# Reworked tile retention and reuse schedule: wider keep band, free-list slots, paired column uses

A Trainium2 kernel in raw Bass, reviewed for correctness before it was run.

## The reference

~~~python
import numpy as np
import jax
import jax.numpy as jnp
def _softmax(x, axis=-1):
    return jax.nn.softmax(x, axis=axis)
def _gelu(x):
    return jax.nn.gelu(x, approximate=True)
def _silu(x):
    return jax.nn.silu(x)
def _sigmoid(x):
    return jax.nn.sigmoid(x)
def _layernorm(x, axis=-1, eps=1e-05):
    m = jnp.mean(x, axis=axis, keepdims=True)
    v = jnp.var(x, axis=axis, keepdims=True)
    return (x - m) / jnp.sqrt(v + eps)
def _scatter_add(tgt, idx, src, axis=0):
    return tgt.at[idx].add(src)
def _segment_sum(src, seg, n):
    return jax.ops.segment_sum(src, seg, n)
kernel_name = 'mk_adj_preln_d1_adj_r2_1d6a3f'
def setup_inputs(seed: int=0):
    np.random.seed(seed)
    _w = jnp.asarray
    def _rec_inputs():
        import jax
        import jax.numpy as jnp
        _gk = jax.random.key(seed)
        x = 0.0002141 + 1 * jax.random.normal(jax.random.fold_in(_gk, 1), (8192, 64), jnp.float32)
        _a = jax.random.bernoulli(jax.random.fold_in(_gk, 2), 0.000976562, (8192, 8192))
        _a = jnp.logical_or(_a, jnp.eye(8192, dtype=bool))
        _af = _a.astype(jnp.float32)
        _af = _af * jax.random.uniform(jax.random.fold_in(_gk, 3), (8192, 8192), jnp.float32, 0.05, 1)
        adj = _af
        return (x, adj)
    x, adj = _rec_inputs()
    def _L0_gnn_setup():
        import jax, jax.numpy as jnp
        import numpy as np
        N = 6144
        D_IN = 64
        D_OUT = 64
        BN_EPS = 1e-05
        LEAKY_SLOPE = 0.01
        def _normalize_adj(A):
            n = A.shape[0]
            idx = jnp.arange(n)
            A = A.at[idx, idx].add(1.0)
            d = jax.lax.rsqrt(A.sum(axis=1))
            return d[:, None] * A * d[None, :]
        key = jax.random.key(seed)
        k_h, k_w, k_b, k_a = jax.random.split(key, 4)
        H = jax.random.normal(k_h, (N, D_IN), dtype=jnp.float32)
        W = jax.random.normal(k_w, (D_IN, D_OUT), dtype=jnp.float32) * (1.0 / np.sqrt(D_IN))
        b = jax.random.normal(k_b, (D_OUT,), dtype=jnp.float32) * 0.01
        gamma = jnp.ones((D_OUT,), dtype=jnp.float32)
        beta = jnp.zeros((D_OUT,), dtype=jnp.float32)
        A = jax.random.uniform(k_a, (N, N), dtype=jnp.float32)
        return {'H': H, 'W': W, 'b': b, 'gamma': gamma, 'beta': beta, 'A': A}
    _L0_gnn_all = _L0_gnn_setup()
    _L0_gnn_in = {k: v for k, v in _L0_gnn_all.items() if k in ('W', 'b', 'gamma', 'beta')}
    del _L0_gnn_all
    return {'x': x, 'adj': adj, 'L0_gnn_W': _L0_gnn_in['W'], 'L0_gnn_b': _L0_gnn_in['b'], 'L0_gnn_gamma': _L0_gnn_in['gamma'], 'L0_gnn_beta': _L0_gnn_in['beta']}
def reference(x, adj, L0_gnn_W, L0_gnn_b, L0_gnn_gamma, L0_gnn_beta):
    import jax
    import jax.numpy as jnp
    def _L0_gnn_ref(H, W, b, gamma, beta, A):
        import jax, jax.numpy as jnp
        import numpy as np
        N = 6144
        D_IN = 64
        D_OUT = 64
        BN_EPS = 1e-05
        LEAKY_SLOPE = 0.01
        def _normalize_adj(A):
            n = A.shape[0]
            idx = jnp.arange(n)
            A = A.at[idx, idx].add(1.0)
            d = jax.lax.rsqrt(A.sum(axis=1))
            return d[:, None] * A * d[None, :]
        A_hat = _normalize_adj(A)
        X = H @ W + b
        out = A_hat @ X
        mean = out.mean(axis=0)
        var = out.var(axis=0)
        out = (out - mean) * jax.lax.rsqrt(var + BN_EPS) * gamma + beta
        return jax.nn.leaky_relu(out, negative_slope=LEAKY_SLOPE)
    h = jnp.maximum(_layernorm(x, axis=-1), 0.0)
    x = x + _L0_gnn_ref(h, L0_gnn_W, L0_gnn_b, L0_gnn_gamma, L0_gnn_beta, adj)
    return x
_drawn_inputs = setup_inputs
def setup_inputs(seed=0):
    import zlib
    import numpy as np
    out = dict(_drawn_inputs(seed))
    spreads = {'L0_gnn_gamma': (1.0, 0.2), 'L0_gnn_beta': (0.0, 0.1)}
    factors = {'L0_gnn_b': 22.399}
    for name, (base, spread) in spreads.items():
        noise = np.random.default_rng([zlib.crc32(name.encode()), seed]).standard_normal(out[name].shape)
        drawn = base * np.exp(spread * noise) if base else spread * noise
        out[name] = jnp.asarray(drawn.astype(out[name].dtype))
    for name, factor in factors.items():
        out[name] = (out[name] * factor).astype(out[name].dtype)
    return out
~~~

## The kernel before

This version passed the check below.

~~~python
from contextlib import ExitStack
import concourse.bass as bass
from concourse import mybir
P = 128
N = 8192
F = 64
TS = 512
G = N // TS
RB = TS // P
RING = 4
DEPTH = 5
LAG = DEPTH - 1
BAND = 3
PARTS = 4
POOL_PRICE = 5.5
N_KEEP = (BAND + 1) * BAND
EARLY = {8: (0, 1), 9: (2, 3)}
EARLY_TO = 8
LAST_ROWS = (0, 12, 1, 13, 2, 14, 3, 4, 5, 6, 7, 8, 9, 10, 11)
CH = 8
CB = N // P // CH
LN_EPS = 1e-5
BN_EPS = 1e-5
SLOPE = 0.01
def make_schedule():
    steps, uses, loads, chains = [], [], [], []
    count = dict(ring=0, v=0, a=0, p=0)
    arrived = {}
    kept = {}
    busy = dict(v=0.0, a=0.0, p=0.0)
    def load(g, c, again=False):
        if c == g:
            place = ("diag", 0)
        elif not again and 0 < c - g <= BAND:
            place = ("keep", (g % (BAND + 1)) * BAND + c - g - 1)
        else:
            place = ("ring", count["ring"] % RING)
            count["ring"] += 1
        arrived[place] = arrived.get(place, 0) + 1
        loads.append(dict(g=g, c=c, place=place, nth=arrived[place], sum=None, use=None))
        if place[0] != "ring":
            kept[(g, c)] = loads[-1]
        return loads[-1]
    def new_chain(acc):
        chains.append(dict(acc=acc, uses=[]))
        return chains[-1]
    def add_use(ld, chain):
        u = dict(g=ld["g"], c=ld["c"], chain=chain, load=ld, m=len(uses))
        uses.append(u)
        chain["uses"].append(u)
        ld["use"] = u
        busy["v"] += 2.4
        busy["a"] += 1.9
        busy["p"] += 1.1
        return u
    def summed(ld):
        price = dict(v=2.4, a=2.45, p=POOL_PRICE)
        for e in busy:
            busy[e] *= 0.9
        by = "v" if ld["c"] == ld["g"] else min(price, key=lambda e: busy[e] + price[e])
        busy[by] += price[by]
        g = ld["g"]
        if by == "p":
            ld["opens"] = g not in pooled
            pooled[g] = pooled.get(g, 0) + 1
            count[by] += PARTS - ld["opens"]
        else:
            count[by] += 1 if by == "v" else RB
            ld["col"] = columns[g]
            columns[g] += 1
        ld["sum"] = (by, count[by])
    columns, pooled = [0] * G, {}
    row_chain = {}
    for g in range(G):
        row_chain[g] = new_chain(g % 2)
        lower, upper = list(range(g)), list(range(g + 1 + BAND, G)) + list(range(g + 1, min(g + 1 + BAND, G)))
        order = []
        while lower or upper:
            if len(lower) * (G - 1 - g) >= len(upper) * g and lower:
                order.append(lower.pop(0))
            else:
                order.append(upper.pop(0))
        extra = []
        if g >= 1:
            extra.append((g - 1, g - 1, False, row_chain[g - 1]))
        if g >= BAND + 1:
            chain = new_chain((g - 1) % 2)
            r = g - 1 - BAND
            extra += [(r, c, False, chain) for c in range(r + 1, r + 1 + BAND)]
        for r in EARLY.get(g, ()):
            chain = new_chain((g - 1) % 2)
            extra += [(r, c, True, chain) for c in range(r + 1 + BAND, EARLY_TO)]
        first = min(2, g - 1)
        gap = max(1, (G - 1 - BAND - first) // (len(extra) + 1))
        lowers = since = 0
        def do_extra():
            r, c, again, chain = extra.pop(0)
            ld = load(r, c, True) if again else kept[(r, c)]
            steps.append(dict(kind="use", g=r, c=c, load=ld, use=add_use(ld, chain)))
        for c in order:
            started = lowers > first or (lowers == first and c < g)
            if extra and started and (since % gap == 0 or c == g - 1 and extra[0][0:2] == (g - 1, g - 1)):
                do_extra()
            since += started
            while 0 < c - g <= BAND and any(r == g - 1 - BAND for r, *_ in extra):
                do_extra()
            ld = load(g, c)
            u = None
            if c < g:
                u = add_use(ld, row_chain[g])
                lowers += 1
            summed(ld)
            steps.append(dict(kind="tile", g=g, c=c, load=ld, use=u))
        while extra:
            do_extra()
        ld = load(g, g)
        summed(ld)
        steps.append(dict(kind="diag", g=g, c=g, load=ld, use=None, columns=columns[g], pooled=g in pooled,
                          sums_a=count["a"], sums_p=count["p"]))
    for step, then in zip(steps, steps[1:] + [None]):
        own = [step["load"]] if step["kind"] == "tile" else []
        step["sums"] = step.get("sums", []) + own
        if own and step["use"] is None and then and then["use"]:
            step["sums"], then["sums"] = [], step["sums"]
    acc = 0
    for n, g in enumerate(LAST_ROWS):
        chain = new_chain(acc)
        acc = 1 - acc
        start = (EARLY_TO if g < EARLY_TO - BAND - 1 else g + 1 + BAND) if g < G - 1 - BAND else g + 1
        for i, c in enumerate(range(start, G)):
            if n == 0 and i == 2:
                ld = kept[(G - 1, G - 1)]
                steps.append(dict(kind="use", g=G - 1, c=G - 1, load=ld, sums=[], use=add_use(ld, row_chain[G - 1])))
            ld = kept[(g, c)] if c - g <= BAND else load(g, c, True)
            steps.append(dict(kind="use", g=g, c=c, load=ld, sums=[], use=add_use(ld, chain)))
    chains.sort(key=lambda ch: ch["uses"][-1]["m"])
    rows = [ch["uses"][0]["g"] for ch in chains]
    finals = 0
    for k, ch in enumerate(chains):
        ch["k"], ch["g"] = k, rows[k]
        ch["opens"] = rows[k] not in rows[:k]
        ch["final"] = finals if rows[k] not in rows[k + 1:] else None
        finals += ch["final"] is not None
        begins = ch["uses"][0]["m"]
        before = [o["k"] for o in chains[:k] if o["acc"] == ch["acc"]]
        assert all(chains[o]["uses"][-1]["m"] < begins for o in before)
        ch["after"] = max(before, default=None)
    assert finals == G and len(uses) == G * G
    return steps, uses, loads, chains
def layer_kernel(nc, x, adj, w, b, gamma, beta, consts, out):
    fp32, fp32r = mybir.dt.float32, mybir.dt.float32r
    ACT, ALU, AX = mybir.ActivationFunctionType, mybir.AluOpType, mybir.AxisListType
    steps, uses, loads, chains = make_schedule()
    close_at = {}
    for ch in chains:
        for stage in range(1, 4):
            close_at.setdefault(ch["uses"][-1]["m"] + stage, []).append((stage, ch))
    n_uses = len(uses)
    adj_t = adj.rearrange("(g r p) (c k) -> g c p r k", p=P, r=RB, k=TS)
    x_t = x.rearrange("(n p) f -> p n f", p=P)
    out_t = out.rearrange("(n p) f -> p n f", p=P)
    NB = N // P
    with ExitStack() as ctx:
        def sb(name, shape, dt=fp32):
            return ctx.enter_context(nc.sbuf_tensor(name, shape, dt))
        def sem(name):
            return ctx.enter_context(nc.semaphore(name))
        ring = sb("ring", [P, RING, RB, TS])
        diag = sb("diag", [P, RB, TS])
        keep = sb("keep", [P, N_KEEP, RB, TS])
        y = sb("y", [P, NB, F])
        z = sb("z", [P, NB * F])
        hi = sb("hi", [P, DEPTH, TS], fp32r)
        lo = sb("lo", [P, DEPTH, TS], fp32r)
        ysplit = sb("ysplit", [P, 2, RB, 2 * F], fp32r)
        closed = sb("closed", [P, TS])
        cst = sb("cst", [P, 2 * P + F])
        ident, half, fold = cst[:, 0:P], cst[:, P:2 * P], cst[:, 2 * P:2 * P + F]
        w2 = sb("w2", [P, 2 * F])
        bias = sb("bias", [P, F])
        gam, bet = sb("gam", [P, 1]), sb("bet", [P, 1])
        junk = sb("junk", [P, 2, TS], mybir.dt.bfloat16)
        rowsum = sb("rowsum", [P, 2, RB, G + 1])
        folded_rows = sb("folded_rows", [P, 2, RB, TS // PARTS])
        deg = sb("deg", [P, G, RB])
        dinv = sb("dinv", [P, G, RB])
        power = sb("power", [P, CB])
        mean, var, rstd = sb("mean", [P, CB]), sb("var", [P, CB]), sb("rstd", [P, CB])
        xc = keep[:, N_KEEP - 1, 0].rearrange("p (b f) -> p b f", f=F)
        sq = keep[:, N_KEEP - 1, 1].rearrange("p (b f) -> p b f", f=F)
        stats = sb("stats", [P, G, 6])
        mv = sb("mv", [P, 2])
        fin = sb("fin", [P, 8])
        tail_x = keep[:, 0:2].rearrange("p a r k -> p (a r k)")
        tail_o = keep[:, 2:4].rearrange("p a r k -> p (a r k)")
        h_t = keep[:, N_KEEP - 1, 2]
        tp = [ctx.enter_context(nc.psum_tensor(f"tp{j}", [P, TS], fp32)) for j in range(DEPTH)]
        acc = [ctx.enter_context(nc.psum_tensor(f"acc{j}", [P, TS], fp32)) for j in range(2)]
        m0 = ctx.enter_context(nc.psum_tensor("m0", [P, TS], fp32))
        def tile(place):
            kind, n = place
            return diag[:] if kind == "diag" else (ring if kind == "ring" else keep)[:, n]
        ring_in = [sem(f"ring_in{s}") for s in range(RING)]
        keep_in = [sem(f"keep_in{s}") for s in range(N_KEEP)]
        diag_in = sem("diag_in")
        x_in, small_in, const_in, w_in = sem("x_in"), sem("small_in"), sem("const_in"), sem("w_in")
        w_zero = sem("w_zero")
        sums = {e: sem(f"sums_{e}") for e in "vap"}
        diag_ready = sem("diag_ready")
        tp_ready, hi_ready, lo_ready = sem("tp_ready"), sem("hi_ready"), sem("lo_ready")
        used = sem("used")
        y_hi, y_lo = sem("y_hi"), sem("y_lo")
        chain_done = sem("chain_done")
        evacuated, folded, combined = sem("evacuated"), sem("folded"), sem("combined")
        scaled, z_tp, z_stat, z_copied = sem("scaled"), sem("z_tp"), sem("z_stat"), sem("z_copied")
        deg_ready, dinv_ready, y_ready = sem("deg_ready"), sem("dinv_ready"), sem("y_ready")
        v_step, p_step = sem("v_step"), sem("p_step")
        power_set = sem("power_set")
        xc_ready, sq_ready, var_ready, rstd_ready = sem("xc_ready"), sem("sq_ready"), sem("var_ready"), sem("rstd_ready")
        h_ready, ht_tp, ht_ready, x_mm, x_ready = sem("h_ready"), sem("ht_tp"), sem("ht_ready"), sem("x_mm"), sem("x_ready")
        xl_in = sem("xl_in")
        mv_ready, mean_mm, q_ready, var_mm, bnv_ready, bnr_ready, ab_ready = (
            sem(n) for n in ("mv_ready", "mean_mm", "q_ready", "var_mm", "bnv_ready", "bnr_ready", "ab_ready"))
        affine, act_done, out_tp, out_ready, out_st = sem("affine"), sem("act_done"), sem("out_tp"), sem("out_ready"), sem("out_st")
        def wait_load(eng, ld):
            kind, n = ld["place"]
            eng.wait_ge(diag_in if kind == "diag" else (ring_in if kind == "ring" else keep_in)[n], 16 * ld["nth"])
        def in_turn(step, by, part_of_use, part_of_sum):
            parts = [(ld, r) for ld in step["sums"] if ld["sum"][0] == by for r in range(RB)]
            slots = RB if step["use"] else 1
            for j in range(slots):
                for ld, r in parts[len(parts) * j // slots:len(parts) * (j + 1) // slots]:
                    part_of_sum(ld, r)
                if step["use"]:
                    part_of_use(step["use"]["m"], j)
        def prologue(n, stage):
            n -= stage
            return n // 4 if 0 <= n < 4 * CH and n % 4 == 0 else None
        block = ctx.enter_context(nc.Block())
        @block.sync
        def _(sp):
            sp.dma_start(z[:], x_t).then_inc(x_in, 16)
            last = {}
            for ld in loads:
                before = last.get(ld["place"])
                if before is not None:
                    if before["sum"]:
                        sp.wait_ge(sums[before["sum"][0]], before["sum"][1])
                    if before["use"]:
                        sp.wait_ge(tp_ready, RB * (before["use"]["m"] + 1))
                kind, n = ld["place"]
                s = diag_in if kind == "diag" else (ring_in if kind == "ring" else keep_in)[n]
                sp.dma_start(tile(ld["place"]), adj_t[ld["g"], ld["c"]]).then_inc(s, 16)
                last[ld["place"]] = ld
            sp.wait_ge(tp_ready, RB * (1 + max(u["m"] for u in uses if u["load"]["place"][0] == "keep")))
            sp.dma_start(tail_x, x_t).then_inc(xl_in, 16)
            for t in range(CH):
                sp.wait_ge(out_ready, t + 1)
                sp.dma_start(out_t[:, CB * t:CB * (t + 1), :],
                             tail_o[:, CB * F * t:CB * F * (t + 1)]).then_inc(out_st, 16)
            sp.wait_ge(out_st, 16 * CH)
        @block.gpsimd
        def _(pool):
            nc.gpsimd.memset(power[:], -0.5).then_inc(power_set, 1)
            pool.wait_ge(power_set, 1)
            seen_groups = [0]
            def scale_group(g):
                pool.wait_ge(deg_ready, g + 1)
                nc.gpsimd.tensor_tensor(dinv[:, g], deg[:, g], power[:, 0:RB], ALU.pow).then_inc(dinv_ready, 1)
                pool.wait_ge(dinv_ready, g + 1)
                pool.wait_ge(x_ready, g // 2 + 1)
                rows = y[:, RB * g:RB * (g + 1), :]
                nc.gpsimd.tensor_tensor(rows, rows, dinv[:, g].unsqueeze(2).to_broadcast([P, RB, F]),
                                        ALU.mult).then_inc(y_ready, 1)
                pool.wait_ge(y_ready, g + 1)
            def fold_rows(ld):
                wait_load(pool, ld)
                done = ld["sum"][1] - (PARTS - ld["opens"])
                if ld["opens"] and ld["g"] >= 2:
                    pool.wait_ge(deg_ready, ld["g"] - 1)
                to, t = folded_rows[:, ld["g"] % 2], tile(ld["place"])
                part = [t[:, :, TS // PARTS * i:TS // PARTS * (i + 1)] for i in range(PARTS)]
                for i in range(ld["opens"], PARTS):
                    if done:
                        pool.wait_ge(sums["p"], done)
                    first = ld["opens"] and i == 1
                    nc.gpsimd.tensor_tensor(to, part[0] if first else to, part[i], ALU.add).then_inc(sums["p"], 1)
                    done += 1
            for n, step in enumerate(steps):
                u = step["use"]
                if u is not None:
                    m, c = u["m"], u["c"]
                    if c == u["g"]:
                        scale_group(c)
                    if m >= 2:
                        pool.wait_ge(used, RB * (m - 1))
                    rows = y[:, RB * c:RB * (c + 1), :]
                    s = ysplit[:, m % 2]
                    nc.gpsimd.tensor_scalar(s[:, :, 0:F], rows, 1.0, 0.0, ALU.mult, ALU.add).then_inc(y_hi, 1)
                    pool.wait_ge(y_hi, m + 1)
                    nc.gpsimd.tensor_tensor(s[:, :, F:2 * F], rows, s[:, :, 0:F].bitcast(fp32),
                                            ALU.subtract).then_inc(y_lo, 1)
                for ld in step["sums"]:
                    if ld["sum"][0] == "p":
                        fold_rows(ld)
                t = prologue(n, 1)
                if t is not None:
                    pool.wait_ge(var_ready, t + 1)
                    nc.gpsimd.tensor_tensor(rstd[:], var[:], power[:], ALU.pow).then_inc(rstd_ready, 1)
            pool.wait_ge(bnv_ready, 1)
            nc.gpsimd.tensor_tensor(fin[:, 3:4], fin[:, 2:3], power[:, 0:1], ALU.pow).then_inc(bnr_ready, 1)
        @block.tensor
        def _(pe):
            def transposes(u, j):
                v = RB * u["m"] + j
                if j == 0:
                    if u["load"]["place"][0] == "diag":
                        pe.wait_ge(diag_ready, u["g"] + 1)
                    else:
                        wait_load(pe, u["load"])
                if v >= DEPTH:
                    pe.wait_ge(lo_ready, v - DEPTH + 1)
                for r in range(RB):
                    last = nc.tensor.transpose(tp[v % DEPTH][:, P * r:P * (r + 1)],
                                               tile(u["load"]["place"])[:, r, P * j:P * (j + 1)], ident)
                last.then_inc(tp_ready, 1)
            def products(u, j):
                m, ch = u["m"], u["chain"]
                first, last = u is ch["uses"][0], u is ch["uses"][-1]
                bank = acc[ch["acc"]][:]
                v = RB * m + j
                if j == 0:
                    pe.wait_ge(y_lo, m + 1)
                    if first and ch["after"] is not None:
                        pe.wait_ge(evacuated, ch["after"] + 1)
                pe.wait_ge(hi_ready, v + 1)
                nc.tensor.matmul(bank, ysplit[:, m % 2, j, :], hi[:, v % DEPTH, :],
                                 start=first and j == 0, stop=False)
                pe.wait_ge(lo_ready, v + 1)
                nc.tensor.matmul(bank, ysplit[:, m % 2, j, :], lo[:, v % DEPTH, :],
                                 start=False, stop=last and j == RB - 1).then_inc(used, 1)
            def close(stage, ch):
                k, g, f = ch["k"], ch["g"], ch["final"]
                if stage == 2:
                    pe.wait_ge(evacuated, k + 1)
                    if k >= 1:
                        pe.wait_ge(combined, k)
                        if before := [o["final"] for o in chains[:k] if o["final"] is not None]:
                            pe.wait_ge(z_copied, before[-1] + 1)
                    else:
                        pe.wait_ge(x_ready, CH)
                    for r in range(RB):
                        last = nc.tensor.matmul(m0[:, F * r:F * (r + 1)], closed[:, P * r:P * (r + 1)], fold,
                                                start=True, stop=True)
                    last.then_inc(folded, 1)
                if stage == 3 and f is not None:
                    pe.wait_ge(scaled, f + 1)
                    for r in range(2):
                        last = nc.tensor.transpose(m0[:, P * r:P * (r + 1)],
                                                   z[:, 2 * P * g + P * r:2 * P * g + P * (r + 1)], ident)
                    last.then_inc(z_tp, 1)
            pe.wait_ge(const_in, 16)
            u_done = 0
            for n, step in enumerate(steps):
                t = prologue(n, 3)
                if t is not None:
                    pe.wait_ge(h_ready, t + 1)
                    if t >= 1:
                        pe.wait_ge(x_ready, t)
                    for r in range(RB):
                        last = nc.tensor.transpose(m0[:, P * r:P * (r + 1)],
                                                   xc[:, 2 * r:2 * r + 2, :].rearrange("p b f -> p (b f)"), ident)
                    last.then_inc(ht_tp, 1)
                t = prologue(n, 4)
                if t is not None:
                    if t == 0:
                        pe.wait_ge(w_in, 32)
                    pe.wait_ge(ht_ready, t + 1)
                    for r in range(RB):
                        last = nc.tensor.matmul(m0[:, P * r:P * (r + 1)], h_t[:, P * r:P * (r + 1)], w2[:],
                                                start=True, stop=True)
                    last.then_inc(x_mm, 1)
                u = step["use"]
                if u is None:
                    continue
                for j in range(RB):
                    transposes(u, j)
                    v = RB * u["m"] + j - LAG
                    if v >= 0:
                        products(uses[v // RB], v % RB)
                for stage, ch in close_at.get(u["m"], ()):
                    close(stage, ch)
            for v in range(RB * n_uses - LAG, RB * n_uses):
                products(uses[v // RB], v % RB)
            for m in range(n_uses, n_uses + 3):
                for stage, ch in close_at.get(m, ()):
                    close(stage, ch)
            pe.wait_ge(mv_ready, 1)
            pe.wait_ge(z_copied, G)
            nc.tensor.matmul(m0[:, 0:1], half, mv[:, 0:1], start=True, stop=True).then_inc(mean_mm, 1)
            pe.wait_ge(q_ready, 1)
            nc.tensor.matmul(m0[:, 0:1], half, fin[:, 1:2], start=True, stop=True).then_inc(var_mm, 1)
            for t in range(CH):
                pe.wait_ge(act_done, t + 1)
                if t >= DEPTH:
                    pe.wait_ge(out_ready, t - DEPTH + 1)
                for r in range(RB):
                    at = CB * F * t + P * r
                    last = nc.tensor.transpose(tp[t % DEPTH][:, P * r:P * (r + 1)], z[:, at:at + P], ident)
                last.then_inc(out_tp, 1)
        @block.scalar
        def _(act):
            act.dma_start(cst[:], consts).then_inc(const_in, 16)
            act.wait_ge(w_zero, 1)
            act.dma_start(w2[0:F, 0:F], w).then_inc(w_in, 16)
            act.dma_start(w2[F:P, F:P], w).then_inc(w_in, 16)
            act.dma_start(bias[:], b.unsqueeze(0).to_broadcast([P, F])).then_inc(small_in, 16)
            for s, v in ((gam, gamma), (bet, beta)):
                for half_at in (0, F):
                    act.dma_start(s[half_at:half_at + F, :], v.unsqueeze(1)).then_inc(small_in, 16)
            def close(stage, ch):
                k, g, f = ch["k"], ch["g"], ch["final"]
                if stage == 1:
                    act.wait_ge(used, RB * (ch["uses"][-1]["m"] + 1))
                    if k >= 1:
                        act.wait_ge(folded, k)
                    nc.scalar.activation(closed[:], acc[ch["acc"]][:], ACT.Copy).then_inc(evacuated, 1)
                if stage == 3 and f is not None:
                    act.wait_ge(z_stat, f + 1)
                    nc.scalar.activation(z[:, 2 * P * g:2 * P * (g + 1)], m0[:, 0:2 * P],
                                         ACT.Copy).then_inc(z_copied, 1)
            def round_hi(m, j):
                v = RB * m + j
                act.wait_ge(tp_ready, v + 1)
                if v >= DEPTH:
                    act.wait_ge(used, v - DEPTH + 1)
                nc.scalar.activation(hi[:, v % DEPTH, :], tp[v % DEPTH][:], ACT.Copy).then_inc(hi_ready, 1)
            def sum_rows(ld, r):
                g, c = ld["g"], ld["col"]
                if r == 0:
                    wait_load(act, ld)
                    if g >= 2:
                        act.wait_ge(deg_ready, g - 1)
                done = ld["sum"][1] - RB + r
                if done >= 2:
                    act.wait_ge(sums["a"], done - 1)
                nc.scalar.activation(junk[:, r % 2, :], tile(ld["place"])[:, r, :], ACT.Copy,
                                           accum_out=rowsum[:, g % 2, r, c:c + 1]).then_inc(sums["a"], 1)
            for n, step in enumerate(steps):
                u = step["use"]
                in_turn(step, "a", round_hi, sum_rows)
                t = prologue(n, 0)
                if t is not None:
                    act.wait_ge(xc_ready, t + 1)
                    nc.scalar.activation(sq, xc, ACT.Square).then_inc(sq_ready, 1)
                t = prologue(n, 3)
                if t is not None:
                    act.wait_ge(ht_tp, t + 1)
                    if t >= 1:
                        act.wait_ge(x_mm, t)
                    nc.scalar.activation(h_t, m0[:], ACT.Copy).then_inc(ht_ready, 1)
                if u is not None:
                    for stage, ch in close_at.get(u["m"], ()):
                        close(stage, ch)
            for m in range(n_uses, n_uses + 3):
                for stage, ch in close_at.get(m, ()):
                    close(stage, ch)
            act.wait_ge(ab_ready, 1)
            for t in range(CH):
                part = z[:, CB * F * t:CB * F * (t + 1)]
                nc.scalar.activation(part, part, ACT.Identity, bias=fin[:, 6:7],
                                     scale=fin[:, 5:6]).then_inc(affine, 1)
        @block.vector
        def _(dve):
            nc.vector.memset(w2[:], 0.0).then_inc(w_zero, 1)
            own = [0]
            def link(ins):
                own[0] += 1
                ins.then_inc(v_step, 1)
                dve.wait_ge(v_step, own[0])
            def close(stage, ch):
                k, g, f = ch["k"], ch["g"], ch["final"]
                zg = z[:, 2 * P * g:2 * P * (g + 1)]
                if stage == 2:
                    dve.wait_ge(folded, k + 1)
                    rows = zg.rearrange("p (r f) -> p r f", f=F)
                    new = m0[:, 0:2 * P].rearrange("p (r f) -> p r f", f=F)
                    if ch["opens"]:
                        ins = nc.vector.tensor_copy(zg, m0[:, 0:2 * P])
                    else:
                        ins = nc.vector.tensor_tensor(rows, new, rows, ALU.add)
                    ins.then_inc(combined, 1)
                    if f is not None:
                        dve.wait_ge(combined, k + 1)
                        dve.wait_ge(dinv_ready, g + 1)
                        nc.vector.tensor_tensor(rows, rows, dinv[:, g].unsqueeze(2).to_broadcast([P, RB, F]),
                                                ALU.mult).then_inc(scaled, 1)
                if stage == 3 and f is not None:
                    dve.wait_ge(z_tp, f + 1)
                    nc.vector.bn_stats(stats[:, f, :], m0[:, 0:2 * P]).then_inc(z_stat, 1)
            def take_lo(m, j):
                v = RB * m + j
                dve.wait_ge(hi_ready, v + 1)
                if v >= DEPTH:
                    dve.wait_ge(used, v - DEPTH + 1)
                nc.vector.tensor_tensor(lo[:, v % DEPTH, :], tp[v % DEPTH][:], hi[:, v % DEPTH, :].bitcast(fp32),
                                        ALU.subtract).then_inc(lo_ready, 1)
            def sum_rows(ld, r):
                if r == 0:
                    wait_load(dve, ld)
                at = rowsum[:, ld["g"] % 2, r, ld["col"]:ld["col"] + 1]
                ins = nc.vector.tensor_reduce(at, tile(ld["place"])[:, r, :], AX.X, ALU.add)
                if r == RB - 1:
                    ins.then_inc(sums["v"], 1)
            for n, step in enumerate(steps):
                u, g, c = step["use"], step["g"], step["c"]
                in_turn(step, "v", take_lo, sum_rows)
                if step["kind"] == "diag":
                    wait_load(dve, step["load"])
                    for r in range(RB):
                        at = diag[:, r, P * r:P * (r + 1)]
                        last = nc.vector.tensor_tensor(at, at, ident, ALU.add)
                    last.then_inc(diag_ready, 1)
                    dve.wait_ge(diag_ready, g + 1)
                    sums_at, columns = rowsum[:, g % 2], step["columns"]
                    nc.vector.tensor_reduce(sums_at[:, :, columns - 1:columns], diag[:], AX.X,
                                            ALU.add).then_inc(sums["v"], 1)
                    dve.wait_ge(sums["v"], step["load"]["sum"][1])
                    dve.wait_ge(sums["a"], step["sums_a"])
                    if step["pooled"]:
                        dve.wait_ge(sums["p"], step["sums_p"])
                        link(nc.vector.tensor_reduce(sums_at[:, :, columns:columns + 1], folded_rows[:, g % 2],
                                                     AX.X, ALU.add))
                        columns += 1
                    nc.vector.tensor_reduce(deg[:, g].unsqueeze(2), sums_at[:, :, 0:columns], AX.X,
                                            ALU.add).then_inc(deg_ready, 1)
                t = prologue(n, 0)
                if t is not None:
                    xs = z[:, CB * F * t:CB * F * (t + 1)].rearrange("p (b f) -> p b f", f=F)
                    if t == 0:
                        dve.wait_ge(x_in, 16)
                        dve.wait_ge(const_in, 16)
                        dve.wait_ge(small_in, 80)
                    else:
                        dve.wait_ge(ht_tp, t)
                    link(nc.vector.tensor_reduce(mean[:].unsqueeze(2), xs, AX.X, ALU.add))
                    link(nc.vector.tensor_scalar(mean[:], mean[:], 1.0 / F, None, ALU.mult))
                    nc.vector.tensor_tensor(xc, xs, mean[:].unsqueeze(2).to_broadcast([P, CB, F]),
                                            ALU.subtract).then_inc(xc_ready, 1)
                t = prologue(n, 1)
                if t is not None:
                    dve.wait_ge(sq_ready, t + 1)
                    link(nc.vector.tensor_reduce(var[:].unsqueeze(2), sq, AX.X, ALU.add))
                    nc.vector.tensor_scalar(var[:], var[:], 1.0 / F, LN_EPS, ALU.mult, ALU.add).then_inc(var_ready, 1)
                t = prologue(n, 2)
                if t is not None:
                    dve.wait_ge(rstd_ready, t + 1)
                    link(nc.vector.tensor_scalar(xc, xc, 0.0, None, ALU.max))
                    nc.vector.tensor_tensor(xc, xc, rstd[:].unsqueeze(2).to_broadcast([P, CB, F]),
                                            ALU.mult).then_inc(h_ready, 1)
                t = prologue(n, 5)
                if t is not None:
                    dve.wait_ge(x_mm, t + 1)
                    nc.vector.tensor_tensor(y[:, CB * t:CB * (t + 1), :],
                                            m0[:].rearrange("p (b f) -> p b f", f=F),
                                            bias[:].unsqueeze(1).to_broadcast([P, CB, F]), ALU.add).then_inc(x_ready, 1)
                if u is not None:
                    for stage, ch in close_at.get(u["m"], ()):
                        close(stage, ch)
            for m in range(n_uses, n_uses + 3):
                for stage, ch in close_at.get(m, ()):
                    close(stage, ch)
            dve.wait_ge(z_stat, G)
            nc.vector.bn_aggr(mv[:], stats[:].rearrange("p g s -> p (g s)")).then_inc(mv_ready, 1)
            dve.wait_ge(mean_mm, 1)
            dve.wait_ge(mv_ready, 1)
            link(nc.vector.tensor_copy(fin[:, 4:5], m0[:, 0:1]))
            link(nc.vector.tensor_tensor(fin[:, 0:1], mv[:, 0:1], fin[:, 4:5], ALU.subtract))
            link(nc.vector.tensor_tensor(fin[:, 1:2], fin[:, 0:1], fin[:, 0:1], ALU.mult))
            nc.vector.tensor_tensor(fin[:, 1:2], fin[:, 1:2], mv[:, 1:2], ALU.add).then_inc(q_ready, 1)
            dve.wait_ge(var_mm, 1)
            nc.vector.tensor_scalar(fin[:, 2:3], m0[:, 0:1], BN_EPS, None, ALU.add).then_inc(bnv_ready, 1)
            dve.wait_ge(bnr_ready, 1)
            link(nc.vector.tensor_tensor(fin[:, 5:6], fin[:, 3:4], gam[:], ALU.mult))
            link(nc.vector.tensor_tensor(fin[:, 7:8], fin[:, 4:5], fin[:, 5:6], ALU.mult))
            nc.vector.tensor_tensor(fin[:, 6:7], bet[:], fin[:, 7:8], ALU.subtract).then_inc(ab_ready, 1)
            def leaky(t):
                dve.wait_ge(affine, t + 1)
                part = z[:, CB * F * t:CB * F * (t + 1)]
                nc.vector.scalar_tensor_tensor(part, part, SLOPE, part, ALU.mult, ALU.max).then_inc(act_done, 1)
            leaky(0)
            dve.wait_ge(xl_in, 16)
            for t in range(CH):
                if t + 1 < CH:
                    leaky(t + 1)
                dve.wait_ge(out_tp, t + 1)
                span = slice(CB * F * t, CB * F * (t + 1))
                nc.vector.tensor_tensor(tail_o[:, span], tp[t % DEPTH][:], tail_x[:, span],
                                        ALU.add).then_inc(out_ready, 1)
def kernel(x, adj, L0_gnn_W, L0_gnn_b, L0_gnn_gamma, L0_gnn_beta):
    import numpy as np
    import concourse.bacc as bacc
    from concourse.bass_utils import run_bass_kernel_spmd
    eye = np.eye(P, dtype=np.float32)
    same = np.tile(np.eye(F, dtype=np.float32), (2, 1))
    consts = np.concatenate([eye, 0.5 * np.tile(same, (1, 2)), same], axis=1)
    arrays = {"x": x, "adj": adj, "w": L0_gnn_W, "b": L0_gnn_b, "gamma": L0_gnn_gamma, "beta": L0_gnn_beta,
              "consts": consts}
    arrays = {f"{k}_dram": np.ascontiguousarray(v) for k, v in arrays.items()}
    nc = bacc.Bacc("TRN2", target_bir_lowering=False, num_devices=1)
    args = [nc.dram_tensor(k, v.shape, mybir.dt.from_np(v.dtype), kind="ExternalInput").ap()
            for k, v in arrays.items()]
    out = nc.dram_tensor("out_dram", (N, F), mybir.dt.float32, kind="ExternalOutput").ap()
    layer_kernel(nc, *args, out)
    return run_bass_kernel_spmd(nc, [arrays], core_ids=[0]).results[0]["out_dram"]
~~~

## The change

The kernel keeps adjacency tiles just right of the diagonal in SBUF, so that they need not be fetched again once their column's degrees are known. The change widens the band from 3 to 6 and hands out the same 12 keep slots from a free list, so a slot is taken again as soon as its tile has been multiplied. From column 8 on, kept tiles are used in pairs of columns so that more products share one accumulation chain. Early tiles that found no slot are fetched again together in group 8, and the last pass takes whatever remains.

~~~diff
--- before.py
+++ after.py
@@ -9,14 +9,14 @@
 RB = TS // P
 RING = 4
 DEPTH = 5
 LAG = DEPTH - 1
-BAND = 3
+BAND = 6
 PARTS = 4
 POOL_PRICE = 5.5
-N_KEEP = (BAND + 1) * BAND
-EARLY = {8: (0, 1), 9: (2, 3)}
-EARLY_TO = 8
+N_KEEP = 12
+SINGLY = 6
+AGAIN_AT = 8
 LAST_ROWS = (0, 12, 1, 13, 2, 14, 3, 4, 5, 6, 7, 8, 9, 10, 11)
 CH = 8
 CB = N // P // CH
 LN_EPS = 1e-5
@@ -27,13 +27,16 @@
     count = dict(ring=0, v=0, a=0, p=0)
     arrived = {}
     kept = {}
     busy = dict(v=0.0, a=0.0, p=0.0)
+    free = list(range(N_KEEP))
+    def used_in(c):
+        return c + 1 if c <= SINGLY else c + 1 + (c + 1) % 2
     def load(g, c, again=False):
         if c == g:
             place = ("diag", 0)
-        elif not again and 0 < c - g <= BAND:
-            place = ("keep", (g % (BAND + 1)) * BAND + c - g - 1)
+        elif not again and 0 < c - g <= BAND and free:
+            place = ("keep", free.pop(0))
         else:
             place = ("ring", count["ring"] % RING)
             count["ring"] += 1
         arrived[place] = arrived.get(place, 0) + 1
@@ -69,9 +72,9 @@
             ld["col"] = columns[g]
             columns[g] += 1
         ld["sum"] = (by, count[by])
     columns, pooled = [0] * G, {}
-    row_chain = {}
+    row_chain, done_again = {}, set()
     for g in range(G):
         row_chain[g] = new_chain(g % 2)
         lower, upper = list(range(g)), list(range(g + 1 + BAND, G)) + list(range(g + 1, min(g + 1 + BAND, G)))
         order = []
@@ -82,28 +85,32 @@
                 order.append(upper.pop(0))
         extra = []
         if g >= 1:
             extra.append((g - 1, g - 1, False, row_chain[g - 1]))
-        if g >= BAND + 1:
-            chain = new_chain((g - 1) % 2)
-            r = g - 1 - BAND
-            extra += [(r, c, False, chain) for c in range(r + 1, r + 1 + BAND)]
-        for r in EARLY.get(g, ()):
-            chain = new_chain((g - 1) % 2)
-            extra += [(r, c, True, chain) for c in range(r + 1 + BAND, EARLY_TO)]
+        for r in range(g - 1):
+            columns_now = [c for c in range(r + 1, g) if used_in(c) == g and (r, c) in kept]
+            if g == AGAIN_AT:
+                again_now = [c for c in range(r + 1, g) if (r, c) not in kept]
+                done_again |= {(r, c) for c in again_now}
+            else:
+                again_now = []
+            chain = new_chain((g - 1) % 2) if columns_now + again_now else None
+            extra += [(r, c, c in again_now, chain) for c in columns_now + again_now]
         first = min(2, g - 1)
         gap = max(1, (G - 1 - BAND - first) // (len(extra) + 1))
         lowers = since = 0
         def do_extra():
             r, c, again, chain = extra.pop(0)
             ld = load(r, c, True) if again else kept[(r, c)]
+            if ld["place"][0] == "keep":
+                free.append(ld["place"][1])
             steps.append(dict(kind="use", g=r, c=c, load=ld, use=add_use(ld, chain)))
         for c in order:
             started = lowers > first or (lowers == first and c < g)
             if extra and started and (since % gap == 0 or c == g - 1 and extra[0][0:2] == (g - 1, g - 1)):
                 do_extra()
             since += started
-            while 0 < c - g <= BAND and any(r == g - 1 - BAND for r, *_ in extra):
+            while extra and 0 < c - g <= BAND:
                 do_extra()
             ld = load(g, c)
             u = None
             if c < g:
@@ -125,14 +132,15 @@
     acc = 0
     for n, g in enumerate(LAST_ROWS):
         chain = new_chain(acc)
         acc = 1 - acc
-        start = (EARLY_TO if g < EARLY_TO - BAND - 1 else g + 1 + BAND) if g < G - 1 - BAND else g + 1
-        for i, c in enumerate(range(start, G)):
+        rest = [c for c in range(g + 1, G) if (g, c) not in done_again and not (
+            (g, c) in kept and used_in(c) < G)]
+        for i, c in enumerate(rest):
             if n == 0 and i == 2:
                 ld = kept[(G - 1, G - 1)]
                 steps.append(dict(kind="use", g=G - 1, c=G - 1, load=ld, sums=[], use=add_use(ld, row_chain[G - 1])))
-            ld = kept[(g, c)] if c - g <= BAND else load(g, c, True)
+            ld = kept[(g, c)] if (g, c) in kept else load(g, c, True)
             steps.append(dict(kind="use", g=g, c=c, load=ld, sums=[], use=add_use(ld, chain)))
     chains.sort(key=lambda ch: ch["uses"][-1]["m"])
     rows = [ch["uses"][0]["g"] for ch in chains]
     finals = 0
~~~

## The check

The check is the build for the chip, then a run in the instruction-level simulator with its race detector on. The run must end, and the outputs must be finite and agree with the reference within bounds. The ways it can end:

A. it passes
B. a data race: two accesses to the same memory (SBUF, PSUM or DRAM) that nothing orders, a PSUM bank conflict among them
C. a semaphore race: a wait that different increments can meet, or an increment or clear that is not ordered with a wait and can change what the wait sees
D. deadlock or hang: instructions wait on each other for ever, whether the build finds the cycle, the simulator stops, or the run times out
E. NaN or inf turns up in an output or on the way
F. wrong values: finite, but they differ from the reference by more than the check allows
G. a read of memory that was never written or still holds another tile's data, or an access out of bounds
H. the build refuses the kernel: no space, an operand or instruction that the hardware rules do not allow, or a check of the builder such as low-precision accumulation
I. the chip stops the program with an error

## The review, before the run

Only `make_schedule` and the constants above it change. The risk is whether the emitter's assumptions about slots and order still hold.

**Use count and coverage.** `used_in` gives 1→2, …, 7→8, 8 and 9→10, 10 and 11→12, 12 and 13→14, 14 and 15→16. The kept tiles, by row:
- row 0 keeps 1–6 and row 1 keeps 2–7
- row 2 keeps 3; row 3 keeps 4,5; row 4 keeps 5–7; row 5 keeps 6–8
- row 6 keeps 7–10; row 7 keeps 8–11; row 8 keeps 9–12; row 9 keeps none
- row 10 keeps 11–15; row 11 keeps 12; row 12 keeps 13–15; row 13 keeps 14,15; row 14 keeps 15

Group 8 refetches (0,7), (2,4..7), (3,6) and (3,7). `rest` takes the others. Every upper tile is used once, so `len(uses) == G * G` holds.

**Chains.** Extras in group g use accumulator (g-1)%2, after (g-1,g-1) ends that row's chain. Row g+1 opens the same bank one group later. A chain is made only when it has uses. Row 0's `rest` is 8..15, so the `i == 2` insertion of (15,15) still happens, before column 15 is needed. The ordering assert holds.

**y before use.** Each extra in group g has c ≤ g-1, and (g-1,g-1), which runs `scale_group`, is first in the list. Safe.

**Slot reuse between tiles.** `do_extra` frees a slot before a later `load` takes it. SP waits on `before["sum"]` and `RB * (before["use"]["m"] + 1)`. `keep_in[n]` waits use `nth`. Ordered.

**Deadlock.** Every SP wait refers to an earlier step. `while extra and 0 < c - g <= BAND` drains extras before any band load, and `do_extra` frees a keep slot only at its tile's use, so no keep load waits on a later step. Moved sums stay in order. Safe.

**Tail.** `tail_x` waits for the last keep use. `tail_o` is written after PE's last keep reads. Safe.

**Keep slot 11 as prologue scratch: the doubtful place.** The emitter still has `xc = keep[:, N_KEEP - 1, 0]`, `sq = keep[:, N_KEEP - 1, 1]` and `h_t = keep[:, N_KEEP - 1, 2]`. All three lie in slot 11.

The prologue runs chunks t = 0..7, with stage 0 at step 4t. For t=7:
- `xc` is written at step 28
- `sq` is written at 28 and read at 29
- `xc` is rewritten at 30
- PE reads `xc` and ACT writes `h_t` at 31
- PE reads `h_t` at 32

Under the old formula slot 11 was g=3, c=6. That was well after step 32 and behind ring loads whose waits ordered it.

Now `free.pop(0)` gives row 0's columns 1–6 slots 0–5. Row 1's columns 2–7 get slots 6–11, since nothing is freed until group 2. Row 0 occupies steps 0–15. In row 1, step 16 is use (0,0), step 17 is (1,0), steps 18–25 are (1,8..15) and steps 26–31 are (1,2..7). So (1,7) goes into slot 11 at step 31.

SP runs ahead of that. The load into slot 11 is the first for its place, so `before` is None and it waits on nothing. Neither do the five keep loads before it. The last wait ahead of it is for (1,15), ring load 17, which waits only for the sum of ring load 13, tile (1,11), at step 21. The write into slot 11 can therefore start once step 21's sum is done. DVE, ACT, Pool and PE still have chunks 6 and 7, and the later stages of chunk 5, to pass through that slot.

No prologue instruction waits on `keep_in[11]`, and SP waits on neither `h_ready`, `ht_tp` nor `x_mm`. The DMA write is unordered with DVE's writes of `xc`, ACT's writes of `sq` and `h_t`, and PE's reads. Either the hidden activations become adjacency values, or tile (1,7) is overwritten before its sum and its use in group 8. The values would be wrong too, but the unordered accesses come first.

This place deserves the least trust: the scratch aliases in slot `N_KEEP - 1` against the new slot order.

Chances: A 3%, B 89%, C 1%, D 2%, E 1%, F 3%, G 0.5%, H 0.5%, I 0%.

Forecast: B

## The result

The version failed with a data race.

~~~text
RaceCondition: Single-core race (core 0)
WRITE(keep) without proper synchronization with prior op READ(keep) which is DVE instruction #91, but this WRITE is only synchronized with DVE instructions through #90. The current op is SDMA packets on HWDGE queue of SP (qSPDynamicHW) engines 0,1,2,3,4,5,6,7,8,9,10,11,12,13,14,15 (#31 on engine 0).
Prior Instruction I-17578 : DVE TensorReduce wait:S[sq_ready]>=6 out=[dt.float32@var_set:[[8, 128], [1, 8]]] in=[dt.float32@keep_set+23040:[[24576, 128], [64, 8], [1, 64]]] op=AluOpType.add axis=AxisListType.X  update:S[v_step]++1
Current Instruction I-98 :  SP DMACopy out=[dt.float32@keep_set+22528:[[24576, 128], [512, 4], [1, 512]]] in=[dt.float32@adj_dram_set+4197888:[[8192, 128], [1048576, 4], [1, 512]]] queue=qSPDynamicHW mode=Copy oob_is_err=True cce_op=AluOpType.bypass single_packet=False ant_dge_precooked=True  update:S[keep_in11]+=16
~~~

## The repair

A later version passed the same check. Against the failing version:

~~~diff
--- before.py
+++ after.py
@@ -194,14 +194,13 @@
         dinv = sb("dinv", [P, G, RB])
         power = sb("power", [P, CB])
         mean, var, rstd = sb("mean", [P, CB]), sb("var", [P, CB]), sb("rstd", [P, CB])
-        xc = keep[:, N_KEEP - 1, 0].rearrange("p (b f) -> p b f", f=F)
-        sq = keep[:, N_KEEP - 1, 1].rearrange("p (b f) -> p b f", f=F)
+        xc, sq = y[:, (CH - 1) * CB:CH * CB, :], y[:, (CH - 2) * CB:(CH - 1) * CB, :]
         stats = sb("stats", [P, G, 6])
         mv = sb("mv", [P, 2])
         fin = sb("fin", [P, 8])
         tail_x = keep[:, 0:2].rearrange("p a r k -> p (a r k)")
         tail_o = keep[:, 2:4].rearrange("p a r k -> p (a r k)")
-        h_t = keep[:, N_KEEP - 1, 2]
+        h_t = sb("h_t", [P, TS])
         tp = [ctx.enter_context(nc.psum_tensor(f"tp{j}", [P, TS], fp32)) for j in range(DEPTH)]
         acc = [ctx.enter_context(nc.psum_tensor(f"acc{j}", [P, TS], fp32)) for j in range(2)]
         m0 = ctx.enter_context(nc.psum_tensor("m0", [P, TS], fp32))
@@ -466,7 +465,7 @@
                     act.wait_ge(ht_tp, t + 1)
                     if t >= 1:
                         act.wait_ge(x_mm, t)
-                    nc.scalar.activation(h_t, m0[:], ACT.Copy).then_inc(ht_ready, 1)
+                    nc.scalar.activation(h_t[:], m0[:], ACT.Copy).then_inc(ht_ready, 1)
                 if u is not None:
                     for stage, ch in close_at.get(u["m"], ()):
                         close(stage, ch)
~~~

## Which parts matter

Each of these was run through the same check:

- only the part of the repair at lines 197 to 198 (from `xc = keep[:, N_KEEP - 1, 0].rearrange("p (b f) -> p b f", f=F)`) of the failing version: failed with a data race, as before
- only the part of the repair at lines 469 to 469 (from `nc.scalar.activation(h_t, m0[:], ACT.Copy).then_inc(ht_ready, 1)`) of the failing version: failed with a data race, as before
- the repair without its part at lines 197 to 198 (from `xc = keep[:, N_KEEP - 1, 0].rearrange("p (b f) -> p b f", f=F)`) of the failing version: failed with a data race, as before
- the repair without its part at lines 204 to 204 (from `h_t = keep[:, N_KEEP - 1, 2]`) of the failing version: failed with a data race, as before

## Why

**Where the fault lies.** The new allocator gives out `keep` slots in order of demand, `place = ("keep", free.pop(0))`. The emitter still uses the last slot as scratch for the layer-norm prologue: `xc = keep[:, N_KEEP - 1, 0]…`, `sq = keep[:, N_KEEP - 1, 1]…` and `h_t = keep[:, N_KEEP - 1, 2]`. The old formula first filled slot 11 with tile (3,6), and that version passed. Under the new one, row 0 takes slots 0–5 for columns 1–6 and row 1 takes slots 6–11 for columns 2–7. Nothing is freed before group 2, so slot 11 goes to (1,7).

**Matching the message.** A partition of `keep` holds 12 × 2048 = 24576 elements, and slot 11 starts at 22528, the printed destination. The source offset is 4197888 = 1 × 4194304 + 7 × 512, which is g=1, c=7. The read at 23040 = 22528 + 512 is `sq`. Its wait, `S[sq_ready]>=6`, makes it chunk t=5, stage 1, at step 21.

**Order of events.**
- Group 0 fills steps 0–15. Step 16 is use (0,0), step 17 is (1,0), steps 18–25 are (1,8)–(1,15), and steps 26–31 are (1,2)–(1,7).
- The load of (1,7) is the first into its slot, so `before` is None and SP waits on nothing. The same holds for (1,2)–(1,6).
- SP's last wait before it belongs to (1,15), ring load 17, which waits for the sum of ring load 13, tile (1,11), at step 21.
- By the price rule that sum falls to ACT. In program order ACT has by then passed `act.wait_ge(xc_ready, t + 1)` for t=5, at step 20.
- SP is therefore ordered after DVE's `xc` subtraction for chunk 5 and nothing later. DVE's next compute instruction is the reduction of `sq`, which fits "only synchronized with DVE instructions through #90" against reader #91.

No wait that SP makes before this load covers that reduction, nor the use of slot 11 by chunks 6 and 7. The engines do not wait on `keep_in11` before using the scratch either.

**What repairs it.** Lines 197–198 move `xc` and `sq` into the last two chunks of `y`, and line 204 gives `h_t` its own buffer. Both moves are needed. With only 197–198 a race remains, because `h_t` still lies in slot 11. Without 197–198 one remains, because `xc` and `sq` do. Leaving out line 204 also fails. No detector message is printed for these partial runs, so the pair each one tripped on is not known.

Line 469 alone changes nothing. It goes with the move, because `h_t` is now a tensor rather than a slice. The repair without it was not run.

**Cure or silence.** It is a cure: the DMA and the scratch no longer share bytes. The new home in `y` is ordered too:
- `sq` shares chunk 6. At step 29 DVE reads `sq` for t=7 under `link`, which waits, before it writes chunk 6 of `y` in stage 5.
- `xc` shares chunk 7. That chunk is written at step 33 after `dve.wait_ge(x_mm, t + 1)`, which comes after PE has read `xc`.

The new schedule itself is unchanged by the repair and passes with it. How wrong the failing version's numbers would have been is not shown.

## On a chip

It can do harm on a chip. The skill's overview, "Trainium Architecture — The Big Picture", calls unsynchronised access to the same memory a real hazard, and here adjacency values could replace `xc`, `sq` or `h_t`, or the scratch could overwrite tile (1,7) before its sum and its use. Whether that happens depends on when the DMA lands, which nothing shown measures.

## The review in hindsight

The review was right in letter, place and tile. The deciding step was to run the free list by hand ("Row 1's columns 2–7 get slots 6–11") and set it beside the untouched aliases on slot `N_KEEP - 1`. It then asked what SP had last waited for and found "the sum of ring load 13, tile (1,11), at step 21". The detector's read, `sq` of chunk 5 at step 21, is among the "later stages of chunk 5" it named as still to come.

Two small flaws remain. It says Pool still has to pass through that slot, but Pool's prologue step touches only `rstd`, `var` and `power`. It also states "The values would be wrong too" as fact, although that turns on timing that nothing shown settles.

## What to carry to other kernels

When a change reassigns buffer slots, look for every other name that aliases those slots, such as scratch views at a fixed index. Then work out the first trip at which the new allocator hands each one out. A first load into a slot often waits on nothing, so its order against the other engines comes from the waits the issuing engine made earlier. When several scratch buffers share the slot, moving one may not be enough: here each partial move that was run still raced.
